# A change to a kernel

A Trainium2 kernel in raw Bass. Each change is traced through the code before it is run; then its result is given, and at the end why.

## The inputs

From the reference program:

~~~python
kernel_name = 'mk_decoder_postln_d1_seqx_r4_6a3bc6'
~~~

The reference program's inputs, by name, type and shape:

~~~text
x: float32 [64, 128, 256]
ctx_1024: float32 [64, 128, 256]
L0_attn_Wq: float32 [256, 256]
L0_attn_Wk: float32 [256, 256]
L0_attn_Wv: float32 [256, 256]
L0_attn_Wf: float32 [256, 256]
L0_attn_bf: float32 [256]
L0_attn_Wg: float32 [256, 256]
L0_attn_Wout: float32 [256, 256]
L0_attn_gamma: float32 [256]
L0_attn_beta: float32 [256]
L0_xattn_Wq: float32 [256, 256]
L0_xattn_bq: float32 [256]
L0_xattn_Wk: float32 [256, 256]
L0_xattn_bk: float32 [256]
L0_xattn_Wv: float32 [256, 256]
L0_xattn_bv: float32 [256]
L0_xattn_Wo: float32 [256, 256]
L0_xattn_bo: float32 [256]
L0_ffn_w_gate: float32 [768, 256]
L0_ffn_w_up: float32 [768, 256]
L0_ffn_w_down: float32 [256, 768]
~~~

## The kernel

This version passes the check below. Parts that the changes do not touch are left out, as marked.

~~~python
from contextlib import ExitStack
import concourse.bass as bass
from concourse import mybir
ALU = mybir.AluOpType
ACT = mybir.ActivationFunctionType
AX = mybir.AxisListType
F32 = mybir.dt.float32
F16 = mybir.dt.float16
BF16 = mybir.dt.bfloat16
I16 = mybir.dt.int16
RMAX = bass.bass_isa.ReduceOp.max
P = 128
B, S, D = 64, 128, 256
H, HD = 16, 16
KC = D // P
HALF = 2
HH = H // HALF
# ... lines 18 to 26 left out
class Chain:
    def __init__(self, eng, sem, start=0):
        self.eng, self.sem, self.start, self.n = eng, sem, start, 0
    def did(self, ins):
        ins.then_inc(self.sem, 1)
        self.n += 1
    def wait(self):
        self.eng.wait_ge(self.sem, self.start + self.n)
    def wait_apart(self, seen):
        self.wait()
        self.eng.sem_inc(seen, 1)
def wait_if(eng, sem, value):
    if not (isinstance(value, int) and value <= 0):
        eng.wait_ge(sem, value)
def setup_block(nc, t, w):
    with ExitStack() as ctx:
        def sb(name, shape, dt=F32):
            return ctx.enter_context(nc.sbuf_tensor(name, shape, dt))
        def sem(name):
            return ctx.enter_context(nc.semaphore(name))
# ... lines 47 to 60 left out
        tps = [ctx.enter_context(nc.psum_tensor(f"setup_ps{i}", [P, 512], F32)) for i in range(2)]
        loaded = sem("setup_loaded")
        ident_set = sem("ident_set")
        vec = sem("setup_vec")
        quantised = sem("setup_quantised")
        turned = sem("setup_turned")
        taken = sem("setup_taken")
        row_made = sem("setup_row_made")
        NT = 16 // 4 + 2 * FC * KC // 4 + KC * FC // 4
        with nc.Block() as block:
            @block.sync
            def _(sp):
                for i, name in enumerate(XW):
                    sp.dma_start(raw[:, i], w[name].rearrange("(c p) d -> p c d", p=P)).then_inc(loaded, 16)
                sp.dma_start(rawf[:, 0], w["up"].rearrange("(c p) d -> p c d", p=P)).then_inc(loaded, 16)
                sp.dma_start(rawf[:, 1], w["gate"].rearrange("(c p) d -> p c d", p=P)).then_inc(loaded, 16)
                sp.dma_start(rawd[:], w["down"].rearrange("(c p) d -> p c d", p=P)).then_inc(loaded, 16)
                for kc in range(KC):
                    rows = slice(kc * P, (kc + 1) * P)
                    for i, name in enumerate(["q", "k", "v", "f"]):
                        sp.dma_start(t["w_rec"][:, kc, :, i, :],
                                     w[name][rows].rearrange("p (h c) -> p h c", h=HALF)).then_inc(loaded, 16)
                    sp.dma_start(t["w_g"][:, kc, :], w["g"][rows]).then_inc(loaded, 16)
                    sp.dma_start(t["w_out"][:, kc, :], w["out"][rows]).then_inc(loaded, 16)
                sp.dma_start(t["bf_row"][:], w["bf"].rearrange("(a d) -> a d", a=1)).then_inc(loaded, 16)
                for dst, src in (("gamma", "gamma"), ("beta", "beta"), ("bq", "bq"), ("bk", "bk")):
                    sp.dma_start(t[dst][:], w[src].rearrange("(c p) -> p c", p=P), allow_slow_non_contiguous=True).then_inc(loaded, 16)
                for dst in ("bv", "bo"):
                    sp.dma_start(t[dst][:], w[dst].partition_broadcast(P)).then_inc(loaded, 16)
                sp.wait_ge(loaded, 16 * 26)
            @block.gpsimd
            def _(pool):
                nc.gpsimd.memset(t["ident"][:], 0.0).then_inc(ident_set, 1)
                pool.wait_ge(ident_set, 1)
                nc.gpsimd.affine_select(out=t["ident"][:], in_=t["ident"][:], compare_op=ALU.not_equal, fill=1.0,
                                        base=0, pattern=[[-1, P]], channel_multiplier=1).then_inc(ident_set, 1)
            @block.vector
            def _(dve):
# ... lines 99 to 102 left out
                ident = t["ident"]
                c.did(V.tensor_copy(t["ident_b"][:], ident[:]))
                c.did(V.tensor_copy(t["ident_h"][:], ident[:]))
                c.did(V.memset(ones[:], 1.0))
                c.did(V.memset(t["ones64"][:], 1.0))
                c.did(V.memset(t["half_pow"][:], -0.5))
                c.did(V.tensor_reduce(t["own"][:], ident.rearrange("p (v d) -> p v d", v=HH), AX.X, ALU.add))
                c.did(V.memset(t["mparts"][:], 0.0))
                c.did(V.tensor_reduce(t["pick"][:], ident.rearrange("p (g h) -> p h g", h=H), AX.X, ALU.add))
                c.wait()
                c.did(V.tensor_copy(t["pick_b"][:], t["pick"][:].unsqueeze(2).to_broadcast([P, H, P])))
                c.did(V.tensor_scalar(t["bq"][:], t["bq"][:], 1.0 / HD ** 0.5, None, ALU.mult))
                c.did(V.tensor_scalar(t["gamma"][:], t["gamma"][:], 0.5, None, ALU.mult))
                c.did(V.tensor_scalar(t["beta"][:], t["beta"][:], 0.5, None, ALU.mult))
                for s in range(2):
                    c.did(V.memset(t["v1"][:, s, :, :, HD], 1.0))
                for raw_, s_, r_, ci, nch in ((rawf, su, ru, cu, 2 * FC), (rawd, sd, rd, cd, KC)):
# ... lines 120 to 122 left out
                    c.did(V.tensor_reduce(s_[:], blocks, AX.X, ALU.max, apply_absolute_value=True))
                    c.wait()
                    c.did(V.tensor_scalar(s_[:], s_[:], 1.0 / 7.0, TINY, ALU.mult, ALU.max))
# ... lines 126 to 128 left out
                    c.did(V.tensor_reduce(top[:], s_.rearrange("p (c n) -> p c n", c=nch), AX.X, ALU.max))
                    c.wait()
                    c.did(V.reciprocal(ci[:], top[:]))
                    c.did(V.tensor_tensor(blocks, blocks, r_[:].unsqueeze(2).to_broadcast([P, nb, QBLOCK]), ALU.mult))
                    c.wait()
                    c.did(V.tensor_scalar(flat, flat, MAGIC, -MAGIC, ALU.add, ALU.add))
                    c.did(V.tensor_tensor(s_.rearrange("p (c n) -> p c n", c=nch), s_.rearrange("p (c n) -> p c n", c=nch),
                                          ci[:].unsqueeze(2).to_broadcast([P, nch, nb // nch]), ALU.mult))
                    c.wait()
                    c.did(V.tensor_tensor(blocks, blocks, s_[:].unsqueeze(2).to_broadcast([P, nb, QBLOCK]), ALU.mult))
                    c.wait()
                dve.sem_inc(quantised, 1)
# ... lines 141 to 146 left out
                for i in range(4):
                    src = bank()
                    V.tensor_copy(t["w_x"][:, i].rearrange("p k o -> p (k o)"), src[:]).then_inc(taken, 1)
                for hi, lo in ([(t["w_uh"], t["w_ul"])] * (2 * FC * KC // 4) + [(t["w_dh"], t["w_dl"])] * (KC * FC // 4)):
                    src = bank()
                    g = n - 5 if hi is t["w_uh"] else n - 5 - 2 * FC * KC // 4
                    h_, l_ = hi[:, g * 512:(g + 1) * 512], lo[:, g * 512:(g + 1) * 512]
                    c.did(V.tensor_copy(h_, src[:]))
                    c.wait()
                    V.tensor_tensor(l_, src[:], h_, ALU.subtract).then_inc(taken, 1)
                dve.wait_ge(row_made, 1)
                c.did(V.tensor_copy(cdt[:], tps[0][0:1, 0:D]))
                c.wait()
                dve.sem_inc(quantised, 1)
                dve.wait_ge(row_made, 2)
                V.tensor_copy(t["top_d"][:], tps[1][:, 0:D]).then_inc(taken, 1)
            @block.tensor
            def _(pe):
                T = nc.tensor
                ident = t["ident"]
                pe.wait_ge(quantised, 1)
                n = 0
                def four(parts):
                    nonlocal n
                    if n >= 2:
                        pe.wait_ge(taken, n - 1)
                    for j, src in enumerate(parts):
                        m = T.transpose(tps[n % 2][:, j * P:(j + 1) * P], src, ident[:])
                    m.then_inc(turned, 1)
                    n += 1
                for i in range(4):
                    four([raw[:, i, oc, kc * P:(kc + 1) * P] for kc in range(KC) for oc in range(KC)])
                up = [rawf[:, a, c_, kc * P:(kc + 1) * P] for kc in range(KC) for a in range(2) for c_ in range(FC)]
                for g in range(len(up) // 4):
                    four(up[4 * g:4 * g + 4])
                dn = [rawd[:, oc, c_ * P:(c_ + 1) * P] for c_ in range(FC) for oc in range(KC)]
                for g in range(len(dn) // 4):
                    four(dn[4 * g:4 * g + 4])
                pe.wait_ge(taken, NT)
                for oc in range(KC):
                    m = T.transpose(tps[0][0:1, oc * P:(oc + 1) * P], cdm[:, oc:oc + 1], ident[:])
                m.then_inc(row_made, 1)
                pe.wait_ge(quantised, 2)
                T.matmul(tps[1][:, 0:D], ones[:], cdt[:], start=True, stop=True).then_inc(row_made, 1)
def recurrence_block(nc, t, x_d, o_d):
    T = 8
# ... lines 193 to 201 stand in the diff
        def sb(name, shape, dt=F32):
            return ctx.enter_context(nc.sbuf_tensor(name, shape, dt))
        def sem(name):
# ... lines 205 to 229 stand in the diff
        o_view = o_d.rearrange("b t (h c) -> h b t c", h=HALF)
        x2_flat = t["x2"].rearrange("p b d -> p (b d)")
        def states_row(h):
            return x2_flat[:, h * IJ * (T + 1):(h + 1) * IJ * (T + 1)] if h < KEPT else last[:]
# ... lines 234 to 247 stand in the diff
                for u in range(2):
                    sp.sem_inc(stored[u], 32)
                def load(pair, slot):
                    for k in range(2):
# ... lines 252 to 258 stand in the diff
                def load_block(i):
                    for p in range(XS):
                        sp.wait_ge(x_turned, CR + XS * (i - 1) + p + 1)
                        load(XS * i + p, p)
                for pair in range(XS):
                    load(pair, pair)
                load_block(1)
                with sp.Fori(0, NB // 2 - 1) as j:
                    for u in range(2):
                        load_block(2 * j + u + 2)
                        store(2 * j + u, u)
                store(NB - 2, 0)
                store(NB - 1, 1)
                for u in range(2):
                    sp.wait_ge(stored[u], 32 + 16 * NB)
            @block.tensor
            def _(pe):
# ... lines 276 to 308 stand in the diff
                    act.wait_ge(projected, 2 * pair + 1)
                    A.activation(xT[:, p % 2].rearrange("p k n -> p (k n)"), tp[p % 2][:, 0:KC * P],
                                 ACT.Copy).then_inc(xT_ready, 1)
# ... lines 312 to 320 stand in the diff
                def spread_gates(i, slot, h):
                    act.wait_ge(qkvg_ready, 2 * (NPJ + T * i + T))
# ... lines 323 to 342 stand in the diff
                turn_out(0, 0)
                turn_out(0, 1)
                for p in range(T // 2):
                    project_out(0, 0, p)
# ... lines 347 to 404 stand in the diff
    CR = 2
    NV, NG = 4, 2
    with ExitStack() as ctx:
        def sb(name, shape, dt=F32):
            return ctx.enter_context(nc.sbuf_tensor(name, shape, dt))
        def sem(name):
            return ctx.enter_context(nc.semaphore(name))
        def bank(name):
            return ctx.enter_context(nc.psum_tensor(name, [P, 512], F32))
        xs = sb("att_x", [P, 2, 2, D])
        cs = sb("att_ctx", [P, 2, 2, D])
        os_ = sb("att_o", [P, 2, 2, D])
        xT = sb("att_xT", [P, KC, 2 * P])
        cT = sb("att_cT", [P, KC, 2 * P])
        on = sb("att_on", [P, 2, D])
        ogb = sb("att_ogb", [P, KC, 2 * P])
        th = sb("att_tanh", [P, KC * 2 * P])
        sg = sb("att_silu", [P, KC * 2 * P])
        yT = sb("att_yT", [P, KC, 2 * P])
        res1 = sb("att_res1", [P, 2, D])
        x1 = sb("att_x1", [P, 2, D])
        x1b = sb("att_x1b", [P, 2, 2, D])
        x1T = sb("att_x1T", [P, KC, 2 * P])
        kT = sb("att_kT", [P, 2, KC, 2 * P])
        qT = sb("att_qT", [P, KC, 2 * P])
        qm = sb("att_qm", [P, 2, KC, 2, HH, P])
        st_o = sb("st_o", [P, 2, 6])
        mv_o = sb("mv_o", [P, 2, 2])
        rs_o = sb("rs_o", [P, 2])
        st_1 = sb("st_1", [P, 2, 6])
        mv_1 = sb("mv_1", [P, 2, 2])
        rs_1 = sb("rs_1", [P, 2])
        st_2 = sb("st_2", [P, 6])
        mv_2 = sb("mv_2", [P, 2])
        rs_2 = sb("rs_2", [P, 1])
        mneg = sb("mneg", [P, H])
        mT = sb("mT", [P, P], BF16)
        e = sb("att_e", [P, 2, 512])
        rc = sb("att_rc", [P, H])
        att = sb("att_att", [P, D])
        attT = sb("att_attT", [P, KC, P])
        res2 = sb("att_res2", [P, D])
        F0, F1, F2, BA = bank("bank_f0"), bank("bank_f1"), bank("bank_f2"), bank("bank_a")
        SB = [bank("bank_s0"), bank("bank_s1")]
        TB = [bank("bank_t0"), bank("bank_t1")]
        F2H = F2[:, 0:64].bitcast(BF16)
        BAV = BA[:, 0:H * (HD + 1)].rearrange("p (h c) -> p h c", h=H)
        a_loaded = [sem(f"a_loaded{i}") for i in range(2)]
        names = """xT_made xT_ready cT_made cT_ready zg_made th_ready on_ready onT_made ogb_ready y_ready
# ... lines 454 to 456 left out
        q = {n: sem(n) for n in names}
        def steps(eng, step):
            step(0, 0, 0, True, False)
            with eng.Fori(0, (NP - 2) // 2) as j:
                for u in range(2):
                    step(2 * j + 1 + u, (1 + u) % 2, j + u, True, True)
            step(NP - 1, 1, (NP - 2) // 2, True, True)
            step(NP, 0, NP // 2, False, True)
        def has_next(p, front):
            return front and not (isinstance(p, int) and p == NP - 1)
        with nc.Block() as block:
            @block.sync
            def _(sp):
                def load(pair, slot):
                    rows = bass.ds(2 * pair, 2)
                    for dst, src in ((xs, x_d), (cs, ctx_d), (os_, o_d)):
                        sp.dma_start(dst[:, slot], src[rows].rearrange("b t d -> t b d")).then_inc(a_loaded[slot], 16)
                load(0, 0)
                load(1, 1)
                with sp.Fori(0, (NP - 2) // 2) as j:
                    for u in range(2):
                        sp.wait_ge(q["x1_ready"], 2 * (2 * j + 1 + u))
                        load(2 * j + 2 + u, u)
            @block.tensor
            def _(pe):
                T = nc.tensor
                ident = t["ident"]
                wx = t["w_x"]
                pe.sem_inc(q["pv_made"], CR)
                def turn4(bank_, src, done):
                    for kc in range(KC):
                        for b in range(2):
                            m = T.transpose(bank_[:, (2 * kc + b) * P:(2 * kc + b + 1) * P],
                                            src[:, b, kc * P:(kc + 1) * P], ident[:])
                    m.then_inc(done, 1)
                def across(bank_, wt, rhs, done):
                    for oc in range(KC):
                        for kc in range(KC):
                            m = T.matmul(bank_[:, oc * 2 * P:(oc + 1) * 2 * P], wt[:, kc, oc * P:(oc + 1) * P],
                                         rhs[:, kc], start=(kc == 0), stop=(kc == KC - 1))
                    m.then_inc(done, 1)
                def along(bank_, lhs, wt, done):
                    for b in range(2):
                        for kc in range(KC):
                            m = T.matmul(bank_[:, b * D:(b + 1) * D], lhs[:, kc, b * P:(b + 1) * P], wt[:, kc],
                                         start=(kc == 0), stop=(kc == KC - 1))
                    m.then_inc(done, 1)
                def scores(n, s, b):
                    for g in range(4):
                        pe.wait_ge(q["s_taken"], 4 * n + g + 1)
                        for m_ in range(4):
                            h = 4 * g + m_
                            m = T.matmul(SB[g % 2][:, m_ * P:(m_ + 1) * P], qm[:, s, h // HH, b, h % HH],
                                         kT[:, s, h // HH, b * P:(b + 1) * P], start=True, stop=True)
# ... lines 511 to 515 left out
                def probs_values(n, s, b):
                    for g in range(5):
# ... lines 518 to 530 left out
                        if g >= 1:
                            pe.wait_ge(q["e_ready"], CR + 4 * n + g)
# ... lines 533 to 537 left out
                def att_turn(n):
                    pe.wait_ge(q["att_ready"], n + 1)
                    for kc in range(KC):
                        m = T.transpose(BA[:, kc * P:(kc + 1) * P], att[:, kc * P:(kc + 1) * P], ident[:])
# ... lines 542 to 547 left out
                def step(p, s, before, front, attn):
                    n0, so = 2 * p - 2, 1 - s
                    if front:
                        pe.wait_ge(a_loaded[s], 48 * (before + 1))
# ... lines 552 to 555 left out
                        pe.wait_ge(q["xT_ready"], p + 1)
                        wait_if(pe, q["mt_ready"], n0)
                        across(F2, t["w_g"], xT, q["zg_made"])
# ... lines 559 to 562 left out
                    if attn:
                        pe.wait_ge(q["q_maskv"], NV * KC * p)
                        pe.wait_ge(q["q_maskg"], NG * KC * p)
                        pe.wait_ge(q["q_maska"], (HH - NV - NG) * KC * p)
# ... lines 567 to 601 left out
            def _(act):
                A = nc.scalar
                act.sem_inc(q["e_ready"], CR)
                def flat(ap):
                    return ap.rearrange("p k n -> p (k n)")
                def shift_out(n):
                    act.wait_ge(q["mt_made"], n + 1)
                    A.activation(mT[:], F2H, ACT.Copy).then_inc(q["mt_ready"], 1)
                def exps(n):
                    for g in range(4):
                        act.wait_ge(q["t_made"], 4 * n + g + 1)
                        act.wait_ge(q["pv_made"], 4 * n + g + 1)
                        A.activation(e[:, g % 2], TB[g % 2][:], ACT.Exp).then_inc(q["e_ready"], 1)
                def att_turned(n):
                    act.wait_ge(q["attT_made"], n + 1)
                    A.activation(flat(attT), BA[:, 0:D], ACT.Copy).then_inc(q["attT_ready"], 1)
                def step(p, s, before, front, attn):
                    n0 = 2 * p - 2
                    if front:
                        act.wait_ge(q["xT_made"], p + 1)
                        A.activation(flat(xT), F0[:], ACT.Copy).then_inc(q["xT_ready"], 1)
                        act.wait_ge(q["cT_made"], p + 1)
                        A.activation(flat(cT), F1[:], ACT.Copy).then_inc(q["cT_ready"], 1)
# ... lines 625 to 630 left out
                    if front:
                        act.wait_ge(q["zg_made"], p + 1)
                        wait_if(act, q["zg_taken"], p)
                        A.activation(th[:], F2[:], ACT.Tanh, scale=0.5).then_inc(q["th_ready"], 1)
# ... lines 635 to 650 left out
                    if front:
                        act.wait_ge(q["x1T_made"], p + 1)
                        A.activation(flat(x1T), F0[:], ACT.Copy).then_inc(q["x1T_ready"], 1)
                    if attn:
                        att_turned(n0 + 1)
                    if front:
                        act.wait_ge(q["q_made"], p + 1)
                        wait_if(act, q["q_maskv"], NV * KC * p)
                        wait_if(act, q["q_maskg"], NG * KC * p)
                        for kc in range(KC):
                            A.activation(qT[:, kc], F1[:, kc * 2 * P:(kc + 1) * 2 * P], ACT.Identity,
                                         bias=t["bq"][:, kc:kc + 1], scale=1.0 / HD ** 0.5).then_inc(q["q_flat"], 1)
                steps(act, step)
            @block.vector
            def _(dve):
                V = nc.vector
                dve.sem_inc(q["s_taken"], CR)
                dve.sem_inc(q["res2_ready"], 1)
                KF, KA = 5, 6
                def maxima(n, c):
                    for g in range(4):
                        dve.wait_ge(q["s_made"], 4 * n + g + 1)
                        V.tensor_reduce(mneg[:, 4 * g:4 * g + 4], SB[g % 2].rearrange("p (h k) -> p h k", h=4),
                                        AX.X, ALU.max, negate=True).then_inc(q["s_taken"], 1)
                    dve.wait_ge(q["s_taken"], CR + 4 * n + 4)
# ... lines 676 to 678 left out
                def softmax_norm(n, c):
                    dve.wait_ge(q["pv_made"], CR + 4 * n + 4)
                    c.did(V.reciprocal(rc[:], BAV[:, :, HD]))
                    c.wait()
                    V.tensor_tensor(att.rearrange("p (h c) -> p h c", h=H), BAV[:, :, 0:HD],
                                    rc[:].unsqueeze(2).to_broadcast([P, H, HD]), ALU.mult).then_inc(q["att_ready"], 1)
                def residual(n, s, b):
                    dve.wait_ge(q["wo_made"], n + 1)
                    V.tensor_tensor(res2[:], BA[:, 0:D], x1b[:, s, b], ALU.add).then_inc(q["res2_ready"], 1)
                def finish(n, c):
# ... lines 689 to 693 left out
                    V.tensor_scalar(mv_2[:, 1:2], mv_2[:, 1:2], EPS, None, ALU.add).then_inc(q["var_2"], 1)
# ... lines 695 to 699 left out
                def norm(src, st, mv, rs, var, rstd, out, ready, p, c):
# ... lines 701 to 706 left out
                    V.tensor_scalar(mv[:, :, 1], mv[:, :, 1], EPS, None, ALU.add).then_inc(var, 1)
                    dve.wait_ge(rstd, p + 1)
                    for b in range(2):
                        V.tensor_scalar(out[:, b], src[:, b], mv[:, b, 0:1], rs[:, b:b + 1],
                                        ALU.subtract, ALU.mult).then_inc(ready, 1)
                def norm_o(p, s, before, c):
                    dve.wait_ge(a_loaded[s], 48 * (before + 1))
                    norm(os_[:, s], st_o, mv_o, rs_o, q["var_o"], q["rstd_o"], on, q["on_ready"], p, c)
                norm_o(0, 0, 0, Chain(dve, q["a_ahead"]))
                def step(p, s, before, front, attn):
# ... lines 717 to 719 left out
                    if front:
                        dve.wait_ge(q["th_ready"], p + 1)
                        V.scalar_tensor_tensor(sg[:], th[:], 1.0, F2[:], ALU.add, ALU.mult).then_inc(q["zg_taken"], 1)
                    if attn:
                        maxima(n0, ca)
                    if front:
                        dve.wait_ge(q["zg_taken"], p + 1)
                        dve.wait_ge(q["ogb_ready"], 2 * p + 2)
                        V.tensor_tensor(yT.rearrange("p k n -> p (k n)"), sg[:], ogb.rearrange("p k n -> p (k n)"),
                                        ALU.mult).then_inc(q["y_ready"], 1)
# ... lines 730 to 742 left out
                    if front:
                        dve.wait_ge(q["wout_made"], p + 1)
                        V.tensor_tensor(res1.rearrange("p b d -> p (b d)"), xs[:, s].rearrange("p b d -> p (b d)"),
                                        F1[:], ALU.add).then_inc(q["res1_ready"], 1)
# ... lines 747 to 753 left out
                    if front:
                        dve.wait_ge(q["q_flat"], 2 * p + 2)
                        for kc in range(KC):
                            for v in range(NV):
                                V.tensor_scalar(qm[:, s, kc, :, v], qT[:, kc].rearrange("p (b n) -> p b n", b=2),
                                                t["own"][:, v:v + 1], None, ALU.mult).then_inc(q["q_maskv"], 1)
# ... lines 760 to 766 left out
            def _(pool):
                G = nc.gpsimd
                def power(var, v, mv, rs, rstd):
                    pool.wait_ge(var, v)
                    G.tensor_tensor(rs, mv, t["half_pow"][:, 0:rs.shape[1]], ALU.pow).then_inc(rstd, 1)
                def step(p, s, before, front, attn):
# ... lines 773 to 775 left out
                    if front:
                        power(q["var_1"], p + 1, mv_1[:, :, 1], rs_1[:], q["rstd_1"])
                        pool.wait_ge(q["x1_ready"], 2 * p + 2)
                        G.tensor_tensor(x1b[:, s], x1[:], t["bo"][:].unsqueeze(1).to_broadcast([P, 2, D]),
                                        ALU.add).then_inc(q["x1b_ready"], 1)
                    if attn:
                        power(q["var_2"], n0 + 1, mv_2[:, 1:2], rs_2[:], q["rstd_2"])
                    if front:
                        pool.wait_ge(q["q_flat"], 2 * p + 2)
                        pool.sem_inc(q["masks_seen"], 1)
                        for kc in range(KC):
                            for v in range(NV, NV + NG):
                                G.tensor_scalar(qm[:, s, kc, :, v], qT[:, kc].rearrange("p (b n) -> p b n", b=2),
                                                t["own"][:, v:v + 1], 0.0, ALU.mult, ALU.add).then_inc(q["q_maskg"], 1)
# ... lines 790 to 793 left out
def feedforward_block(nc, t, g_d, u_d, out_d):
# ... lines 795 to 797 left out
    CR = 2
# ... lines 799 to 801 left out
    with ExitStack() as ctx:
        def sb(name, shape, dt=F32):
            return ctx.enter_context(nc.sbuf_tensor(name, shape, dt))
        def sem(name):
            return ctx.enter_context(nc.semaphore(name))
# ... lines 807 to 817 left out
        banks = [ctx.enter_context(nc.psum_tensor(f"ff_bank{i}", [P, 512], F32)) for i in range(6)]
# ... lines 819 to 821 left out
        def chunk_products(T, bank_, a, c, tile, done):
# ... lines 823 to 826 left out
            m.then_inc(done, 1)
        def low16(ap):
            return ap.bitcast(I16).rearrange("p (n two) -> p n two", two=2)[:, :, 0]
        with ExitStack() as c1:
# ... lines 831 to 833 left out
            q = {n: c1.enter_context(nc.semaphore("s1_" + n)) for n in
                 "part all vchain split turned kept made maxed".split()}
            with nc.Block() as block:
                @block.vector
                def _(dve):
# ... lines 839 to 842 left out
                    dve.sem_inc(q["part"], 1)
# ... lines 844 to 848 left out
                    dve.sem_inc(q["maxed"], 6)
# ... lines 850 to 882 left out
                    dve.sem_inc(q["part"], 1)
# ... lines 884 to 901 left out
                def _(pe):
                    T = nc.tensor
                    pe.sem_inc(q["turned"], 4)
# ... lines 905 to 928 left out
                def _(act):
                    act.sem_inc(q["kept"], 2)
                    with act.Fori(0, NT) as n:
                        for part in range(2):
                            act.wait_ge(q["turned"], 4 + 2 * n + part + 1)
                            nc.scalar.activation(xq[:, bass.ds(n, 1), part].rearrange("p a k n -> p (a k n)"),
                                                 turnb[part][:], ACT.Copy).then_inc(q["kept"], 1)
        def middle_sweep(name, a, scratch, pre):
            with ExitStack() as c2:
                def sb2(nm, shape, dt=F32):
                    return c2.enter_context(nc.sbuf_tensor(name + nm, shape, dt))
# ... lines 940 to 944 left out
                q = {n_: c2.enter_context(nc.semaphore(name + n_)) for n_ in
                     "made seen rounded floated sigged ready backed chain outs maxed part all".split()}
                loaded, stored = ([c2.enter_context(nc.semaphore(f"{name}{n_}{i}")) for i in range(2)]
# ... lines 948 to 950 left out
                with nc.Block() as block:
# ... lines 952 to 959 left out
                    def _(act):
                        A = nc.scalar
# ... lines 962 to 967 left out
                        def floats(i, k):
# ... lines 969 to 971 left out
                            A.activation(rf[:, z], r[:, z], ACT.Copy, bias=-MAGIC).then_inc(q["floated"], 1)
# ... lines 973 to 977 left out
                        first = floats if pre else sigmoid
# ... lines 979 to 985 left out
                    def _(pool):
                        G = nc.gpsimd
                        def floats(i, k):
# ... lines 989 to 991 left out
                            pool.sem_inc(q["seen"], 1)
                            G.tensor_scalar(rf[:, z], r[:, z], 1.0, -MAGIC, ALU.mult,
                                            ALU.add).then_inc(q["floated"], 1)
                        with pool.Fori(0, NT // U) as i:
                            if not pre:
                                floats(i, 0)
                            for k in range(U * FC):
# ... lines 999 to 1001 left out
                                if c % HC == 0:
                                    pool.wait_ge(stored[c // HC], 16 * (n + 1))
# ... lines 1004 to 1006 left out
                                G.tensor_tensor(ob[:, c // HC, c % HC * TOK:(c % HC + 1) * TOK], other[:, z],
                                                rf[:, z], ALU.mult).then_inc(q["outs"], 1)
# ... lines 1009 to 1011 left out
                    def _(dve):
                        V = nc.vector
                        dve.sem_inc(q["rounded"], 6)
                        dve.sem_inc(q["outs"], NS)
                        dve.sem_inc(q["maxed"], FC)
                        def rounded(i, k):
# ... lines 1018 to 1020 left out
                            V.tensor_scalar(r[:, z], banks[c][:], cf[:, a * FC + c:a * FC + c + 1], MAGIC,
                                            ALU.mult, ALU.add).then_inc(q["rounded"], 1)
                        def factor(i, k):
                            n, c, z = place(i, k)
                            if pre:
                                if c % HC == 0:
                                    dve.wait_ge(loaded[c // HC], 16 * (n + 1))
                                V.tensor_scalar(other[:, z], ib[:, c // HC, c % HC * TOK:(c % HC + 1) * TOK],
                                                one(K_2), MAGIC, ALU.mult, ALU.add).then_inc(q["ready"], 1)
                            else:
                                dve.wait_ge(q["sigged"], n * FC + c + 1)
                                V.tensor_scalar(other[:, z], other[:, z], SIG_TOP, MAGIC16,
                                                ALU.min, ALU.add).then_inc(q["ready"], 1)
                        def largest(i, k):
                            n, c, z = place(i, k)
                            dve.wait_ge(q["outs"], NS + n * FC + c + 1)
                            V.tensor_reduce(top[:, c, bass.ds(n, 1)], ob[:, c // HC, c % HC * TOK:(c % HC + 1) * TOK],
                                            AX.X, ALU.max, apply_absolute_value=True).then_inc(q["maxed"], 1)
# ... lines 1039 to 1047 left out
                        dve.sem_inc(q["part"], 1)
# ... lines 1049 to 1070 left out
                    def _(sp):
                        for s in range(2):
                            sp.sem_inc(stored[s], 16)
                        def part(d, n, s):
                            return d[bass.ds(n, 1), :, s * HC * TOK:(s + 1) * HC * TOK].rearrange("a p n -> (a p) n")
                        def load(n, s):
                            sp.dma_start(ib[:, s], part(scratch[0], n, s)).then_inc(loaded[s], 16)
                        def store(n, s):
                            sp.wait_ge(q["outs"], NS + FC * n + HC * (s + 1))
                            sp.dma_start(part(scratch[1], n, s), ob[:, s]).then_inc(stored[s], 16)
# ... lines 1081 to 1090 left out
                        for s in range(2):
                            sp.wait_ge(stored[s], 16 + 16 * NT)
# ... lines 1093 to 1095 left out
        with ExitStack() as c4:
            def sb4(nm, shape, dt=F32):
                return c4.enter_context(nc.sbuf_tensor("s4_" + nm, shape, dt))
# ... lines 1099 to 1109 left out
            q = {n_: c4.enter_context(nc.semaphore("s4_" + n_)) for n_ in
                 "rounded high floated low made scaled var rstd outs chain".split()}
            loaded, stored = ([c4.enter_context(nc.semaphore(f"s4_{n_}{i}")) for i in range(2)]
                              for n_ in ("loaded", "stored"))
            with nc.Block() as block:
                @block.sync
                def _(sp):
                    for s in range(2):
                        sp.sem_inc(stored[s], 16)
                    def load(n, s):
                        sp.dma_start(pin[:, s], u_d[bass.ds(n, 1)].rearrange("a p n -> (a p) n")).then_inc(loaded[s], 16)
                    def store(n, s):
                        sp.wait_ge(q["outs"], BT + BT * (n + 1))
                        sp.dma_start(out_d[bass.ds(n * BT, BT)].rearrange("b t d -> t b d"), ob[:, s]).then_inc(stored[s], 16)
                    load(0, 0)
                    load(1, 1)
                    for n in (0, 1):
                        sp.wait_ge(q["floated"], n + 1)
                        load(n + 2, n)
                    with sp.Fori(0, NT // 2 - 2) as j:
                        for u in range(2):
                            sp.wait_ge(q["floated"], 2 * j + u + 3)
# ... lines 1132 to 1135 left out
                    for s in range(2):
                        sp.wait_ge(stored[s], 16 + 8 * NT)
                @block.scalar
                def _(act):
                    A = nc.scalar
                    with act.Fori(0, NT // 2) as j:
                        for u in range(2):
# ... lines 1143 to 1145 left out
                            A.activation(whole[:, u], pin[:, u], ACT.Copy, bias=-MAGIC).then_inc(q["floated"], 1)
                            act.wait_ge(q["floated"], n + 1)
                            act.wait_ge(q["made"], 2 * n + 2)
                            for h in halves:
                                A.activation(hi[:, u, h], whole[:, u, h], ACT.Copy).then_inc(q["high"], 1)
                @block.tensor
                def _(pe):
                    T = nc.tensor
                    pe.sem_inc(q["made"], 4)
                    with pe.Fori(0, NT // 2) as j:
                        for u in range(2):
                            n = 2 * j + u
                            pe.wait_ge(q["low"], 4 + 2 * n + 2)
                            for b in range(BT):
                                bank_ = banks[2 * u + b // 2][:, b % 2 * D:(b % 2 + 1) * D]
# ... lines 1161 to 1172 left out
                def _(pool):
                    G = nc.gpsimd
                    def low(n, s):
                        for i, h in enumerate(halves):
                            pool.wait_ge(q["high"], 2 * n + i + 1)
                            G.tensor_tensor(lo[:, s, h], whole[:, s, h], hi[:, s, h], ALU.subtract).then_inc(q["low"], 1)
# ... lines 1179 to 1191 left out
                def _(dve):
# ... lines 1193 to 1226 left out
                    def step(n, s, before, first=False, last=False):
# ... lines 1228 to 1242 left out
def decoder_layer(nc, x_d, ctx_d, w, out_d):
    with ExitStack() as ctx:
        def sb(name, shape, dt=F32):
            return ctx.enter_context(nc.sbuf_tensor(name, shape, dt))
# ... lines 1247 to 1252 left out
            "ident": sb("ident", [P, P]), "ident_b": sb("ident_b", [P, P], BF16), "ident_h": sb("ident_h", [P, P], F16),
# ... lines 1254 to 1259 left out
        with ExitStack() as early:
            def se(name, shape, dt=F32):
                return early.enter_context(nc.sbuf_tensor(name, shape, dt))
# ... lines 1263 to 1299 left out
~~~

## The check

Each version is built for the chip and then run in the instruction-level simulator with its race detector on. The run must end, and the outputs must be finite and agree with the reference within bounds. A version can fail by a data race, a semaphore race, a deadlock, NaN or inf, wrong values, a read of memory that it has not written, or a refusal by the build. The simulator fills memory that was never written with NaN and refuses most reads of bytes that still belong to an earlier tile.

## Change 1, to the kernel above

~~~diff
--- before.py
+++ after.py
@@ -193,9 +193,8 @@
     NB = S // T
     XS = 4
     R = 4
-    KV_POOL = (5,)
-    KV_VECTOR = [h for h in range(HH) if h not in KV_POOL]
     NPJ = 4
+    NG = HH // 2
     IJ = HD * HD
     KEPT = HH - 1
     with ExitStack() as ctx:
@@ -205,25 +204,26 @@
             return ctx.enter_context(nc.semaphore(name))
         xin = sb("rec_x", [P, XS, D])
         xT = sb("rec_xT", [P, 2, KC, P])
-        qkv = sb("rec_qkv", [P, 2, T, 3, P])
-        gate = sb("rec_gate", [P, 2, T + 1, P])
+        qkv = sb("rec_qkv", [P, 2, 3, P, T])
+        gate = sb("rec_gate", [P, 2, P, T + 1])
         last = sb("rec_last", [P, IJ * (T + 1)])
         spread = sb("rec_spread", [P, 2, IJ * (T + 1)])
         outb = sb("rec_out", [P, 2, T, P])
         tp = [ctx.enter_context(nc.psum_tensor(f"rec_tp{i}", [P, 512], F32)) for i in range(2)]
         pj = [ctx.enter_context(nc.psum_tensor(f"rec_pj{i}", [P, 512], F32)) for i in range(NPJ)]
+        sums = [ctx.enter_context(nc.psum_tensor(f"rec_sum{i}", [P, 512], F32)) for i in range(2)]
         x_loaded = [sem(f"x_loaded{i}") for i in range(XS)]
         x_turned = sem("x_turned")
         xT_ready = sem("xT_ready")
         projected = sem("projected")
         qkvg_ready = sem("qkvg_ready")
-        kv_v = sem("kv_v")
-        kv_g = sem("kv_g")
+        kv_made = sem("kv_made")
         scanned = sem("scanned")
         gates_spread = sem("gates_spread")
         carried = sem("carried")
         sq_made = sem("sq_made")
         summed = sem("summed")
+        taken = sem("taken")
         stored = [sem(f"stored{i}") for i in range(2)]
         zeroed = sem("rec_zeroed")
         CR = 2
@@ -234,14 +234,9 @@
         def states(h):
             return states_row(h).rearrange("p (i j t) -> p i j t", i=HD, j=HD)
         def over(ap, h, axis, n):
-            ap = ap[:, :, h * HD:(h + 1) * HD].rearrange("p t c -> p c t")
-            return ap.unsqueeze(axis).to_broadcast([P, HD, HD, n])
-        def product_kv(eng, engine, i, slot, h, done):
-            eng.wait_ge(summed, HH * i + h + 1)
-            eng.wait_ge(carried, HH * i + h + 1)
-            eng.wait_ge(qkvg_ready, 2 * (NPJ + T * i + T))
-            engine.tensor_tensor(states(h)[:, :, :, 1:], over(qkv[:, slot, :, 2], h, 2, T), over(qkv[:, slot, :, 1], h, 1, T),
-                                 ALU.mult).then_inc(done, 1)
+            return ap[:, h * HD:(h + 1) * HD].unsqueeze(axis).to_broadcast([P, HD, HD, n])
+        def total_of(g):
+            return sums[g % 2][:, 0:2 * P]
         with nc.Block() as block:
             @block.sync
             def _(sp):
@@ -252,7 +247,7 @@
                         sp.dma_start(xin[k * B:(k + 1) * B, slot, :], x_d[:, bass.ds(pair * 2 + k, 1), :]
                                      .rearrange("b a d -> b (a d)")).then_inc(x_loaded[slot], 16)
                 def store(i, slot):
-                    sp.wait_ge(summed, HH + HH * (i + 1))
+                    sp.wait_ge(taken, NG + NG * (i + 1))
                     for h in range(HALF):
                         sp.dma_start(o_view[h][:, bass.ds(i * T, T), :],
                                      outb[h * B:(h + 1) * B, slot]).then_inc(stored[slot], 16)
@@ -276,33 +271,62 @@
                 E = nc.tensor
                 pe.sem_inc(x_turned, CR)
                 pe.sem_inc(projected, 3)
-                with pe.Fori(0, NB) as i:
-                    for p in range(T // 2):
-                        pair = i * (T // 2) + p
-                        pe.wait_ge(x_loaded[p % XS], 32 * (i + 1))
-                        pe.wait_ge(xT_ready, pair + 1)
+                pe.sem_inc(summed, NG)
+                def project(i, p):
+                    pair = i * (T // 2) + p
+                    pe.wait_ge(x_loaded[p % XS], 32 * (i + 1))
+                    pe.wait_ge(xT_ready, pair + 1)
+                    for kc in range(KC):
+                        m = E.transpose(tp[p % 2][:, kc * P:(kc + 1) * P], xin[:, p % XS, kc * P:(kc + 1) * P],
+                                        t["ident"][:])
+                    m.then_inc(x_turned, 1)
+                    pe.wait_ge(xT_ready, CR + pair + 1)
+                    for k in range(2):
+                        step = i * T + 2 * p + k
+                        pe.wait_ge(qkvg_ready, 2 * step + 2)
+                        bank_ = pj[(2 * p + k) % NPJ]
                         for kc in range(KC):
-                            m = E.transpose(tp[p % 2][:, kc * P:(kc + 1) * P], xin[:, p % XS, kc * P:(kc + 1) * P],
-                                            t["ident"][:])
-                        m.then_inc(x_turned, 1)
-                        pe.wait_ge(xT_ready, CR + pair + 1)
-                        for k in range(2):
-                            step = i * T + 2 * p + k
-                            pe.wait_ge(qkvg_ready, 2 * step + 2)
                             for h in range(HALF):
-                                o = pj[(2 * p + k) % NPJ][h * B:(h + 1) * B, :]
-                                for kc in range(KC):
-                                    E.matmul(o, xT[:, p % 2, kc, k * B:(k + 1) * B],
-                                             t["w_rec"][:, kc, h].rearrange("p a c -> p (a c)"),
-                                             start=(kc == 0), stop=False)
-                                m = E.matmul(o[:, 3 * P:], t["ones64"][:], t["bf_row"][:, h * P:(h + 1) * P],
-                                             start=False, stop=True)
-                            m.then_inc(projected, 1)
+                                E.matmul(bank_[h * B:(h + 1) * B, :], xT[:, p % 2, kc, k * B:(k + 1) * B],
+                                         t["w_rec"][:, kc, h].rearrange("p a c -> p (a c)"),
+                                         start=(kc == 0), stop=False)
+                        for h in range(HALF):
+                            m = E.matmul(bank_[h * B:(h + 1) * B, 3 * P:], t["ones64"][:], t["bf_row"][:, h * P:(h + 1) * P],
+                                         start=False, stop=True)
+                        m.then_inc(projected, 1)
+                def total(i, g):
+                    pe.wait_ge(sq_made, HH * i + 2 * g + 2)
+                    pe.wait_ge(taken, NG * i + g + 3)
+                    for k in range(2):
+                        for j in range(HD):
+                            m = E.matmul(total_of(g)[:, k * P:(k + 1) * P].rearrange("p (i t) -> p i t", i=HD),
+                                         t["ident"][:], states(2 * g + k)[:, :, j, 1:], start=(j == 0), stop=(j == HD - 1))
+                    m.then_inc(summed, 1)
+                for p in range(T // 2):
+                    project(0, p)
+                for p in range(T // 2):
+                    project(1, p)
+                    if p >= 2:
+                        total(0, p - 2)
+                with pe.Fori(2, NB) as i:
+                    project(i, 0)
+                    project(i, 1)
+                    total(i - 2, 2)
+                    total(i - 2, 3)
+                    project(i, 2)
+                    total(i - 1, 0)
+                    project(i, 3)
+                    total(i - 1, 1)
+                total(NB - 2, 2)
+                total(NB - 2, 3)
+                for g in range(NG):
+                    total(NB - 1, g)
             @block.scalar
             def _(act):
                 A = nc.scalar
                 act.sem_inc(xT_ready, CR)
                 act.sem_inc(qkvg_ready, 2 * NPJ)
+                act.sem_inc(taken, NG)
                 def turn_out(i, p):
                     pair = i * (T // 2) + p
                     act.wait_ge(x_turned, CR + pair + 1)
@@ -312,9 +336,15 @@
                 def project_out(i, slot, p):
                     for s in (2 * p, 2 * p + 1):
                         act.wait_ge(projected, 3 + T * i + s + 1)
-                        A.activation(qkv[:, slot, s].rearrange("p a c -> p (a c)"), pj[s % NPJ][:, 0:3 * P],
+                        A.activation(qkv[:, slot, :, :, s], pj[s % NPJ][:, 0:3 * P].rearrange("p (a c) -> p a c", a=3),
                                      ACT.Copy).then_inc(qkvg_ready, 1)
-                        A.activation(gate[:, slot, 1 + s], pj[s % NPJ][:, 3 * P:], ACT.Sigmoid).then_inc(qkvg_ready, 1)
+                        A.activation(gate[:, slot, :, 1 + s], pj[s % NPJ][:, 3 * P:], ACT.Sigmoid).then_inc(qkvg_ready, 1)
+                def take(i, slot, g, before):
+                    if g == 0:
+                        act.wait_ge(stored[slot], 32 * before + 32)
+                    act.wait_ge(summed, NG + NG * i + g + 1)
+                    A.activation(outb[:, slot, :, g * 2 * HD:(g + 1) * 2 * HD].rearrange("p t (k i) -> p k i t", k=2),
+                                 total_of(g).rearrange("p (k i t) -> p k i t", k=2, i=HD), ACT.Copy).then_inc(taken, 1)
                 def carry(i, h):
                     act.wait_ge(scanned, HH + HH * i + h + 1)
                     A.activation(states(h)[:, :, :, 0], states(h)[:, :, :, T], ACT.Copy).then_inc(carried, 1)
@@ -323,20 +353,25 @@
                     act.wait_ge(scanned, HH * i + HH + h - 1)
                     A.activation(spread[:, h % 2].rearrange("p (i j t) -> p i j t", i=HD, j=HD),
                                  over(gate[:, slot], h, 2, T + 1), ACT.Copy).then_inc(gates_spread, 1)
-                def ahead(i, slot):
+                def ahead(i, slot, before, first=False, last=False):
                     for h in range(HH):
-                        if h < 2:
-                            turn_out(i + 1, h)
-                        if h == 3:
-                            act.wait_ge(summed, HH * i + HH)
-                        if 3 <= h < 3 + T // 2:
-                            project_out(i + 1, 1 - slot, h - 3)
-                        if h in (3, 4):
-                            turn_out(i + 1, h - 1)
+                        if not last:
+                            if h < 2:
+                                turn_out(i + 1, h)
+                            if h == 3:
+                                wait_if(act, sq_made, HH * i)
+                            if 3 <= h < 3 + T // 2:
+                                project_out(i + 1, 1 - slot, h - 3)
+                            if h in (3, 4):
+                                turn_out(i + 1, h - 1)
                         if h < HH - 1:
                             spread_gates(i, slot, h + 1)
-                        else:
+                        elif not last:
                             spread_gates(i + 1, 1 - slot, 0)
+                        if h in (1, 3, 5) and not first:
+                            take(i - 1, 1 - slot, (h + 1) // 2, 0)
+                        if h == HH - 1:
+                            take(i, slot, 0, before)
                         carry(i, h)
                 act.wait_ge(zeroed, 3)
                 act.sem_inc(carried, HH)
@@ -347,58 +382,49 @@
                     if p + 2 < T // 2:
                         turn_out(0, p + 2)
                 spread_gates(0, 0, 0)
+                ahead(0, 0, 0, first=True)
                 with act.Fori(0, NB // 2 - 1) as j:
-                    for u in range(2):
-                        ahead(2 * j + u, u)
-                ahead(NB - 2, 0)
-                for h in range(HH):
-                    if h < HH - 1:
-                        spread_gates(NB - 1, 1, h + 1)
-                    carry(NB - 1, h)
+                    ahead(2 * j + 1, 1, j)
+                    ahead(2 * j + 2, 0, j + 1)
+                ahead(NB - 1, 1, NB // 2 - 1, last=True)
+                for g in range(1, NG):
+                    take(NB - 1, 1, g, 0)
             @block.vector
             def _(dve):
                 V = nc.vector
-                dve.sem_inc(summed, HH)
                 dve.sem_inc(scanned, HH)
                 def kv(j, r, h):
-                    if h in KV_VECTOR:
-                        product_kv(dve, V, R * j + r, r % 2, h, kv_v)
+                    i = R * j + r
+                    dve.wait_ge(summed, NG * i + h // 2 + 1)
+                    dve.wait_ge(carried, HH * i + h + 1)
+                    dve.wait_ge(qkvg_ready, 2 * (NPJ + T * i + T))
+                    V.tensor_tensor(states(h)[:, :, :, 1:], over(qkv[:, r % 2, 2], h, 2, T), over(qkv[:, r % 2, 1], h, 1, T),
+                                    ALU.mult).then_inc(kv_made, 1)
                 def scan(j, r, h):
                     i = R * j + r
-                    if h in KV_VECTOR:
-                        dve.wait_ge(kv_v, len(KV_VECTOR) * i + KV_VECTOR.index(h) + 1)
-                    else:
-                        dve.wait_ge(kv_g, len(KV_POOL) * i + KV_POOL.index(h) + 1)
+                    dve.wait_ge(kv_made, HH * i + h + 1)
                     dve.wait_ge(carried, HH * i + h + 1)
                     dve.wait_ge(gates_spread, HH * i + h + 1)
                     V.tensor_tensor_scan(states_row(h), spread[:, h % 2], states_row(h), 0.0,
                                          ALU.mult, ALU.add).then_inc(scanned, 1)
-                def total(j, r, h):
-                    dve.wait_ge(sq_made, HH * (R * j + r) + h + 1)
-                    if h == 0:
-                        dve.wait_ge(stored[r % 2], 32 * (R // 2 * j + r // 2 + 1))
-                    V.tensor_reduce(outb[:, r % 2, :, h * HD:(h + 1) * HD].rearrange("p t c -> p c t"),
-                                    states(h)[:, :, :, 1:].rearrange("p i j t -> p i t j"),
-                                    AX.X, ALU.add).then_inc(summed, 1)
                 with dve.Fori(0, NB // R) as j:
-                    for n in range(R * HH + 4):
-                        for stage, late in ((scan, 1), (kv, 0), (total, 4)):
-                            if 0 <= n - late < R * HH:
-                                stage(j, (n - late) // HH, (n - late) % HH)
+                    for n in range(R * HH + 1):
+                        if n:
+                            scan(j, (n - 1) // HH, (n - 1) % HH)
+                        if n < R * HH:
+                            kv(j, n // HH, n % HH)
             @block.gpsimd
             def _(pool):
                 G = nc.gpsimd
-                G.memset(gate[:, :, 0], 0.0).then_inc(zeroed, 1)
+                G.memset(gate[:, :, :, 0], 0.0).then_inc(zeroed, 1)
                 G.memset(x2_flat[:, 0:KEPT * IJ * (T + 1)].rearrange("p (n t) -> p n t", t=T + 1)[:, :, 0], 0.0).then_inc(zeroed, 1)
                 G.memset(last.rearrange("p (n t) -> p n t", t=T + 1)[:, :, 0], 0.0).then_inc(zeroed, 1)
                 with pool.Fori(0, NB // R) as j:
                     for r in range(R):
                         i = R * j + r
                         for h in range(HH):
-                            if h + 2 in KV_POOL:
-                                product_kv(pool, G, i, r % 2, h + 2, kv_g)
                             pool.wait_ge(carried, HH + HH * i + h + 1)
-                            G.tensor_tensor(states(h)[:, :, :, 1:], states(h)[:, :, :, 1:], over(qkv[:, r % 2, :, 0], h, 1, T),
+                            G.tensor_tensor(states(h)[:, :, :, 1:], states(h)[:, :, :, 1:], over(qkv[:, r % 2, 0], h, 1, T),
                                             ALU.mult).then_inc(sq_made, 1)
 def attention_block(nc, t, x_d, ctx_d, o_d):
     NP = B // 2
~~~

### Trace

1. Hunks in order.
- Constants: `KV_POOL` and `KV_VECTOR` go; `NG = HH // 2` = 4.
- Buffers: `qkv` becomes [P,2,3,P,T] and `gate` [P,2,P,T+1]. Two PSUM banks `sums` arrive. `kv_v` and `kv_g` give way to `kv_made` and `taken`.
- Helpers: `over` loses its transpose, `product_kv` is gone, `total_of` is new.
- `store` waits on `taken`.
- PE: `project` reordered, `total` added, explicit schedule.
- ACT: new layouts, `take`, `ahead` with first/last.
- DVE: all kv products, scan, no reduction. Pool: only the q product.

2. Space. PSUM: `tp` 2 + `pj` 4 + `sums` 2 = 8 banks of 2 KiB, exactly the partition. The attention block also opens eight (`F0`, `F1`, `F2`, `BA`, two `SB`, two `TB`), so no outer scope holds one. `qkv` and `gate` keep their element counts; semaphores are two out, two in.

3. Do the new layouts agree at every use? ACT writes `qkv[:, slot, :, :, s]`, [P,3,128], from `pj[...][:, 0:3 * P]` split by a=3; the weight order q,k,v,f gives q=0, k=1, v=2. DVE reads `qkv[:, r % 2, 2]` and `[..., 1]`, Pool reads `0`. `over` slices [P,16,T], then unsqueezes: axis 2 gives an index over i for v, axis 1 an index over j for k and q, as before. `gate[:, slot, :, 1 + s]` fills columns 1..8, and `G.memset(gate[:, :, :, 0], 0.0)` fills column 0 before `act.wait_ge(zeroed, 3)`. All nine columns have a writer. Each operand has at most three free dimensions.

4. `project` now runs kc outside h. With B=64, h=0 writes partitions 0-63 and h=1 writes 64-127 of one bank. Does `start` for h=1 erase the open group of h=0? The order is h0 start, h1 start, h0 add, h1 add. The Trainium skill's PSUM page gives the zero region as the bank times the 32-partition quadrants written, and calls groups in different quadrants independent. h=1 clears quadrants 2 and 3 only. The bias adds to columns 384..511 already set. The increment sits on the last matmul, and the TensorE page says matmuls complete in program order.

5. `total(i, g)`: stationary is the identity, moving is `states(2 * g + k)[:, :, j, 1:]`, [P,16,8], N=128, output `total_of(g)[:, k*P:(k+1)*P]` as (i t). Sixteen j steps accumulate. The k=1 start clears bits of the whole bank, but the k=0 group has ended and its data remain. Both operands are in SBUF, the output in PSUM. `take` reads (k i t) and writes `outb` column g*32 + k*16 + i, which is head 2g+k: correct place.

6. Can a bank of `sums` be overwritten before its `take`? With n = 4i+g, PE waits `taken` >= n+3, and the start value is 4, so n-1 takes are done: takes 0..n-2. Bank n%2 was last used by n-2. ACT may then read n-1 in the other bank, so no collision.

7. State hazards. `kv(i, h)` waits `summed` >= 4i + h//2 + 1; start value 4, so `total(i-1, h//2)` has finished; for i=0 the values 1..4 are met at once. `carried` orders it after the carry read. `total` waits `sq_made` >= 8i+2g+2, both heads multiplied. Pool waits `carried` for the same block, hence after scan, hence after kv.

8. Slot reuse of `qkv`: block i+1 overwrites block i-1 after `wait_if(act, sq_made, HH * i)`. `sq_made` 8i means the q product (i-1,7) is done; it follows carry, scan and kv of head 7, and each scan waits `kv_made` in order, so DVE readers are done too. At i=0 the wait is skipped; slot 1 has no earlier reader.

9. Does the new PE order deadlock with ACT? Block 0: `project(1, 2)` needs `turn_out(1, 2)` and `project_out(1, 1, 0)`, both in `ahead(0)` at h=3. Its matmul waits: step 12 asks `qkvg_ready` 26 = 8 + 18, steps 0..8. `total(0, 0)` needs carries 0 and 1, earlier. Then `project(1, 3)` transposes serve `turn_out(1, 3)` at h=4, and `total(0, 1)` needs carry 3. At h=7 `take(0, 0, 0)` asks `summed` 5, met.

10. Middle trip, PE i=2 against `ahead(1)`. `project(2, 0)` and `(2, 1)` need turns at h=0 and 1. `total(0, 2)` asks `taken` 5: take 0 at the end of `ahead(0)`. `total(0, 3)` asks 6: take 1 at h=1. `turn_out(2, 2)` at h=3 therefore finds its transposes. `project(2, 2)` follows; `total(1, 0)` asks 7: take 2 at h=3, before `turn_out(2, 3)` at h=4. `total(1, 1)` asks 8: take 3 at h=5. `kv(1, 4)` needs `total(0, 2)`, available by then; carry(1,4) at h=4 is served. No cycle.

11. Last trip. The loop ends with `total(14, 1)`; then `total(14, 2)` asks 61, `total(14, 3)` 62, `total(15, 0)` 63, `total(15, 1)` 64, met by takes (14,0) to (14,3), the last in `ahead(15)` at h=5. Take (15,0) comes at h=7 and the remaining three after. All 64 totals pair with 64 takes.

12. `outb` reuse: `take` with g=0 waits `stored[slot]` >= 32*before+32. Block 2j+1 passes j, block 2j+2 passes j+1, block 15 passes 7: the earlier stores of that slot, 32 each. `store(i)` waits `taken` >= 4 + 4(i+1). SP reaches store(0) after `load_block(2)`, needing only block 1's transposes. store(1) comes after block 2's transposes, well before take (3,1,0). The full increment of both DMAs is awaited.

13. DVE: at n=8 it does scan(0,7), then kv(1,0), needing `summed` 5 and `qkvg_ready` 40, both met before the last carry of `ahead(0)`. Across an R boundary the order is scan(31), then kv of the next block: same dependencies. `spread[h % 2]` reuse is held by the unchanged `scanned` wait.

14. Weighing. No fault was met. The riskiest new access is PE reading the states while DVE rewrites them for the next block, closed by `dve.wait_ge(summed, NG * i + h // 2 + 1)`; the next is the interleaved start flags, closed by quadrant independence. The dtype of `x2` is left out. The forecast is that the version passes.

Verdict before the run: it passes the check (chance of passing: 88 in 100).

### Result

The version passed the check. It also gave the right result on a Trainium2 chip.

## Why change 1 passed

A near version failed with a data race:

~~~text
PsumBankConflict: PSUM bank conflict (core 0): Activation READ(rec_sum0) and the earlier PE WRITE(rec_sum0) both use PSUM bank 6, partitions 0-31, and nothing orders them: the earlier instruction is PE instruction #231 and engine Activation is only synchronized with PE instructions through #199.
Prior Instruction I-722 :  PE Matmult out=[dt.float32@rec_sum0_set+384:[[512, 128], [1, 128]]] in=[dt.float32@x2_set+7048:[[16384, 128], [144, 16], [1, 8]], dt.float32@ident_set:[[128, 128], [1, 128]]] start_tensor_calc=False stop_tensor_calc=True tile_size=(128, 128) tile_position=(0, 0)  update:S[summed]++1
[cut]
~~~

From that version to this one:

~~~diff
--- before.py
+++ after.py
@@ -237,5 +237,5 @@
             return ap[:, h * HD:(h + 1) * HD].unsqueeze(axis).to_broadcast([P, HD, HD, n])
         def total_of(g):
-            return sums[g // 2][:, g % 2 * 2 * P:(g % 2 + 1) * 2 * P]
+            return sums[g % 2][:, 0:2 * P]
         with nc.Block() as block:
             @block.sync
@@ -297,5 +297,5 @@
                 def total(i, g):
                     pe.wait_ge(sq_made, HH * i + 2 * g + 2)
-                    pe.wait_ge(taken, NG * i + g + 1)
+                    pe.wait_ge(taken, NG * i + g + 3)
                     for k in range(2):
                         for j in range(HD):
~~~

The version holds because two sums in flight never share a bank. Number the totals n = 4i + g. `return sums[g % 2][:, 0:2 * P]` puts n and n-1 in different banks, and n-2 in the same bank as n. `pe.wait_ge(taken, NG * i + g + 3)` asks for n + 3. Since `act.sem_inc(taken, NG)` starts the count at 4, n - 1 takes are done by then, so `take` n-2 has finished before its bank is written. ACT may still read n-1, in the other bank.

The near version used `sums[g // 2]`, with g = 0 and 1 in two halves of one bank, and waited only for n + 1. That covers the last use of the same half, n-4, but not the neighbour. `total(0, 1)` asked `taken` 2, which the start value 4 met at once, so no `take` held it back. The message names a PE write at `rec_sum0_set+384` with stop set: the k = 1 part of an odd g in that bank, so g = 1. The Activation read of `rec_sum0`, synchronised only through PE #199 and not #231, is likely the `take` of g = 0. Disjoint columns do not help: the Trainium skill's PSUM page says two engines on one bank and quadrant collide whatever the address. That page and the message agree.

The trace in hindsight. Step 6 decided it: its count of takes 0..n-2 is right, and it names the other bank for n-1, exactly what the near version lacked. The values 5 to 8 in step 10 and 61 to 64 in step 11 recount correctly, as do 26 in step 9 and 40 in step 13.

Step 1 is loose: "Pool: only the q product" is false, since Pool also keeps three memsets, one with a new index.

Step 14 named the rewrite of the states and the start flags as the riskiest places and left out the `sums` banks; the near run shows the banks were the place that broke. Its open doubt, the dtype of `x2`, is settled by the near message: `dt.float32@x2_set`. The chip result supports the interleaved start flags of step 4, which otherwise rest on a skill page.

To carry over. When matmul sums are moved into PSUM for another engine to evacuate, check by bank which sum that engine may still be reading when the next is written, and count the wait from its start value; separate column halves of one bank are not enough.
